# A change to a kernel

A Trainium2 kernel in raw Bass. Each change is traced through the code before it is run; then its result is given, and at the end why.

## The inputs

From the reference program:

~~~python
kernel_name = 'mk_conv_preact_d2_conv_nhwc256_f69d02'
~~~

The reference program's inputs, by name, type and shape:

~~~text
x: float32 [8, 64, 64, 256]
L0_conv_dw_w: float32 [3, 3, 1, 256]
L0_conv_dw_b: float32 [256]
L0_conv_om_w: float32 [256, 864]
L0_conv_om_b: float32 [864]
L0_conv_vp_w: float32 [256, 256]
L0_conv_vp_b: float32 [256]
L0_conv_op_w: float32 [256, 256]
L1_conv_kernel: float32 [3, 3, 256, 256]
L1_conv_bias: float32 [256]
~~~

## The kernel

This version passes the check below. Parts that the changes do not touch are left out, as marked.

~~~python
from contextlib import ExitStack
import concourse.bass as bass
import numpy as np
from concourse import mybir
F32 = mybir.dt.float32
BF16 = mybir.dt.bfloat16
ALU = mybir.AluOpType
ACT = mybir.ActivationFunctionType
AX_X = mybir.AxisListType.X
P = 128
H = W = 64
HW = H * W
C = 256
CH = C // P
G, GC = 32, 8
TAPS = 9
Q = P // G
QR = H // Q
SR = 4
STEPS = QR // SR
TOK = SR * W
WR = SR + 4
VR, VW = QR + 4, W + 4
D5 = 5
SHIFTS = D5 * D5
TB = TOK // P
PBUF = 4
AHEAD_BUF = PBUF - 2
# ... lines 29 to 37 stand in the diff
GROUP = C // 32
KROWS, CB = 3 * 32, P // 32
FARTHEST = H - 1
EPS = 1e-5
def at_least(eng, sem, value):
    if not isinstance(value, int) or value > 0:
        eng.wait_ge(sem, value)
def row_groups(j):
    return [0, 1] if j == 0 else [j + 1]
def value_units(j):
    return V_UNITS * len(row_groups(j))
def following(n, j):
    return (n, j + 1) if j < STEPS - 1 else (n + 1, 0)
def previous(n, j):
    return (n, j - 1) if j > 0 else (n - 1, STEPS - 1)
def is_step(n, j, m, i):
# ... lines 54 to 78 stand in the diff
def shares(count, part, parts):
    return range(count * part // parts, count * (part + 1) // parts)
def first_stats(nc, x, consts, tables):
    PIECES = 4
    SIZE = HW // PIECES
    with ExitStack() as ctx:
        sb = lambda name, shape, dt=F32: ctx.enter_context(nc.sbuf_tensor(name, shape, dt))
        sem = lambda name: ctx.enter_context(nc.semaphore(name))
# ... lines 87 to 91 left out
        with nc.Block() as block:
            @block.sync
            def _(sp):
                for h in range(CH):
                    for i in range(PIECES):
                        at = slice(SIZE * i, SIZE * (i + 1))
                        sp.dma_start(xt[:, h, at], x[0, P * h:P * h + P, at]).then_inc(x_loaded[PIECES * h + i], 16)
# ... lines 99 to 110 left out
def group_tables(nc, mv, consts, tables, NI, u):
    NS = NI * CH
    with ExitStack() as ctx:
        sb = lambda name, shape, dt=F32: ctx.enter_context(nc.sbuf_tensor(name, shape, dt))
        sem = lambda name: ctx.enter_context(nc.semaphore(name))
        mean = sb(u + "mean", [P, NS])
        var = sb(u + "var", [P, NS])
        ps = ctx.enter_context(nc.psum_tensor(u + "ps", [P, 2, 512], F32))
        v, pe_done, act_done = sem(u + "v"), sem(u + "pe"), sem(u + "act")
        with nc.Block() as block:
# ... lines 121 to 144 left out
                nc.tensor.matmul(ps[:, 0, 0:NS], consts["mean8"][:, :], mean[:, :],
                                 start=True, stop=True).then_inc(pe_done, 1)
                pe.wait_ge(v, 5)
                nc.tensor.matmul(ps[:, 1, 0:NS], consts["mean8"][:, :], var[:, :],
                                 start=True, stop=True).then_inc(pe_done, 1)
            @block.scalar
            def _(act):
                act.wait_ge(v, 6)
                nc.scalar.activation(var[:, :], var[:, :], ACT.Sqrt).then_inc(act_done, 1)
# ... lines 154 to 160 left out
    return [(2, 3, 2, 3)], [(0, 2, 0, 3), (2, 3, 0, 2)]
def layer0(nc, x, zeros, w_dram, x2, consts, tables, mv2, reach, NI):
    with ExitStack() as ctx:
# ... lines 164 to 171 stand in the diff
        over = sb("over", [P, 2, TOK], BF16)
        over_sum = sb("over_sum", [P, 2, TAPS])
        over_max = sb("over_max", [P, 1])
        mwy = sb("mwy", [P, 3, TOK])
        wsum = sb("wsum", [P, D5, D5, TOK])
        prod = sb("prod", [P, GC * TOK])
# ... lines 178 to 190 left out
        mean1 = sb("mean1", [P, CH])
        var1 = sb("var1", [P, CH])
        gmean = sb("gmean", [P, 2, CH])
        gn_tri = sb("gn_tri", [KROWS, 2, CB * 2, CH])
        omw = sb("omw", [P, CH, 27, G])
        vpw = sb("vpw", [P, CH, GC, G])
# ... lines 197 to 206 left out
        ps_bg = psum("ps_bg", [P, 2, 512])
        ps_add = psum("ps_add", [P, TB, GC, P])
        weights_loaded, diag_made, val_zero = sem("weights_loaded"), sem("diag_made"), sem("val_zero")
        win_loaded, win_normed = sem("win_loaded"), sem("win_normed")
# ... lines 211 to 213 left out
        bg_full, bg_free = sem("bg_full"), sem("bg_free")
# ... lines 215 to 220 left out
        x_ahead = [sem("x_ahead0"), sem("x_ahead1")]
        sums_made, gx_step = sem("sums_made"), sem("gx_step")
        gx_root = sem("gx_root")
# ... lines 224 to 235 stand in the diff
            if NI > 2:
                with eng.Fori(1, NI - 1) as n:
                    for j in range(STEPS):
# ... lines 239 to 245 left out
        def has_next(n):
            return not (isinstance(n, int) and n == NI - 1)
# ... lines 248 to 251 left out
        def image(v, n):
            return v[n] if isinstance(n, int) else v[bass.ds(n, 1)].rearrange("n p h r w -> p (n h) r w")
        def window_edge(q, j):
            lo = QR * q + SR * j - 2
            return max(0, -lo), WR - max(0, lo + WR - H)
        with nc.Block() as block:
            @block.sync
            def _(sp):
                def spread_scales(n):
                    sp.wait_ge(gx_step, gx_made(n))
                    for ky in range(3):
# ... lines 263 to 280 stand in the diff
                    for q in (2 * qp, 2 * qp + 1):
                        for ky in range(3):
                            r0 = QR * q + SR * j + ky - 1
                            lo, hi = max(0, -r0), min(SR, H - r0)
                            src = image(x_v, n)[:, h].rearrange("(c p) r w -> p c r w", p=32)
                            sp.dma_start(dst_all[32 * ky:32 * ky + 32, :, q, lo:hi, :], src[:, :, r0 + lo:r0 + hi, :])\
                                .then_inc(loaded, 16)
                    zero_rows = zeros[0:32].rearrange("p h r w -> p (h r) w")
                    if j == 0 and qp == 0:
                        sp.dma_start(dst_all[0:32, :, 0, 0, :], zero_rows).then_inc(loaded, 16)
                    elif j == STEPS - 1 and qp == 1:
                        sp.dma_start(dst_all[64:96, :, Q - 1, SR - 1, :], zero_rows).then_inc(loaded, 16)
                def store_x2(n, j):
                    s = STEPS * n + j
                    sp.wait_ge(stats2, 4 * (s + 1))
                    for q in (1, 2, 3, 0):
                        r0 = QR * q + SR * j
                        sp.dma_start(image(x2_v, n)[:, :, r0:r0 + SR, :],
# ... lines 299 to 304 stand in the diff
                for dst, name in ((dww, "dww3"), (eye3, "eye3"), (dwb, "dwb"), (omw, "omw"), (omb, "omb"), (vpw, "vpw"),
                                  (vpb, "vpb"), (opw, "opw_cg")):
                    sp.dma_start(dst[:], w_dram[name]).then_inc(weights_loaded, 16)
# ... lines 308 to 340 stand in the diff
            def _(pool):
# ... lines 342 to 351 stand in the diff
                    for q in range(Q):
                        r0 = QR * q + SR * j
                        nc.gpsimd.dma_start(xres[:, :, q, :].rearrange("p h (r w) -> p h r w", w=W),
                                            x_v[n][:, :, r0:r0 + SR, :], accum_op=ALU.add).then_inc(xres_added, 16)
                for n in range(NI):
                    for j in range(STEPS):
# ... lines 358 to 367 stand in the diff
                return n * 2 * sum(tri_loads(i, qp) for i in range(STEPS)) + 2 * sum(tri_loads(i, qp) for i in range(j)) \
# ... lines 369 to 376 stand in the diff
                    nc.scalar.activation(gn[:, j % 2, :, :], gx[:, :, :], ACT.Copy).then_inc(gn_kept, 1)
# ... lines 378 to 391 stand in the diff
                    last.then_inc(win_normed, 1)
                def normalise_tri(n, j, h, qp):
                    if tri_of(n, j, h) is tri_first:
                        act.wait_ge(tri_first_loaded[qp], 16 * tri_loads(j, qp))
                    else:
                        act.wait_ge(tri_loaded[qp], 16 * (tri_loads_before(n, j, h, qp) + tri_loads(j, qp)))
                    parts = [(0, KROWS, 2 * qp, 2 * qp + 2, 0, SR)]
                    if j == 0 and qp == 0:
                        parts = [(0, KROWS, 0, 1, 1, SR), (32, 64, 0, 1, 0, 1), (64, KROWS, 0, 1, 0, 1),
                                 (0, KROWS, 1, 2, 0, SR)]
                    elif j == STEPS - 1 and qp == 1:
                        parts = [(0, KROWS, Q - 2, Q - 1, 0, SR), (0, KROWS, Q - 1, Q, 0, SR - 1),
                                 (0, 64, Q - 1, Q, SR - 1, SR)]
                    for c in range(CB):
                        for p0, p1, q0, q1, r0, r1 in parts:
                            v = tri_of(n, j, h)[p0:p1, c, q0:q1, r0:r1, :]
# ... lines 408 to 421 stand in the diff
                        if g == 0:
                            parts = [(0, G, 2, SR), (G, 2 * G, 0, SR), (2 * G, P, 0, SR)]
                        elif g == STEPS:
                            parts = [(0, 2 * G, 0, SR), (2 * G, 3 * G, 0, SR), (3 * G, P, 0, 2)]
                        for p0, p1, r0, r1 in parts:
                            last = nc.scalar.activation(
                                val[p0:p1, c, SR * g + r0:SR * g + r1, 2:2 + W], src[p0:p1, r0:r1, :],
                                ACT.Identity, bias=vpb[p0:p1, c:c + 1])
                    last.then_inc(bg_free, 1)
                def hats(n, j, k):
                    t = (STEPS * n + j) * TAPS + k
                    par = (j + k) % 2
                    at_least(act, prod_done, t - 1)
                    for a in range(2):
# ... lines 436 to 438 left out
                        nc.scalar.activation(hat[:, par, a, 1, :], d, ACT.Abs, bias=b).then_inc(abs_done, 1)
                        nc.scalar.activation(hat[:, par, a, 0, :], d, ACT.Relu, bias=nb, scale=-1.0)
                        nc.scalar.activation(hat[:, par, a, 2, :], d, ACT.Relu, bias=b).then_inc(om_free, 1)
# ... lines 442 to 450 left out
                    nc.scalar.activation(hat[:, par, :, 1, :], hat[:, par, :, 1, :], ACT.Copy, bias=1.0,
                                         scale=-1.0).then_inc(hat_full, 1)
                def summed(s):
                    act.wait_ge(add_done, SHIFTS * (s + 1))
                    for tb in range(TB):
# ... lines 456 to 493 stand in the diff
                def step(n, j, first, last):
                    s = STEPS * n + j
# ... lines 496 to 542 stand in the diff
                    keep_x2(STEPS * NI - 1, u, at + BACK_UNITS + u, u % 2)
# ... lines 544 to 554 stand in the diff
                            out = ps_bg[32 * c:32 * c + 32, par, :].rearrange("p (q r w) -> p q r w", q=2, w=W)
                            src = tri_of(n, j, h)[:, c, 2 * qp:2 * qp + 2, :, o0 + kx - 1:o1 + kx - 1]
# ... lines 557 to 611 stand in the diff
                    if uv == 0:
                        at_least(pe, add_out, s)
                    for tb in range(TB):
                        for c in range(GC):
                            mm = nc.tensor.matmul(ps_add[:, tb, c, :], pv[:, (j + uv) % PBUF, c, P * tb:P * tb + P],
                                                  consts["ident"][:, :], start=uv == 0 and c % 4 == 0,
                                                  stop=uv == SHIFTS - 1, is_transpose=True, skip_group_check=True)
                    mm.then_inc(add_done, 1)
# ... lines 620 to 624 left out
                for k in range(2):
                    for i in range(3):
                        offsets(0, 0, k, i)
                def step(n, j, first, last):
                    s = STEPS * n + j
                    n1, j1 = following(n, j)
                    def add_next(k, i):
                        if k < SAMPLED and not first:
# ... lines 633 to 688 stand in the diff
                for v in (tri, tri_first):
                    nc.vector.memset(v[KROWS:P, :, :, :, :], 0.0).then_inc(val_zero, 1)
                for v in (val[:, :, :, 0:2], val[:, :, :, VW - 2:VW]):
# ... lines 692 to 695 left out
                dve.wait_ge(weights_loaded, WL)
# ... lines 697 to 703 left out
                def sums_ahead(n, j, half):
                    dve.wait_ge(x_ahead[half], 16 * (CH * n + j + 1))
                    for i in range(HW // 1024):
                        last = nc.vector.bn_stats(bs1[:, j, HW // 1024 * half + i, :], ahead[half][:, 512 * i:512 * i + 512])
                    last.then_inc(sums_made, 1)
                def scales_ahead(n, j, part):
                    def after(i, ins):
                        ins.then_inc(gx_step, 1)
                        dve.wait_ge(gx_step, GX_STEPS * n + 1 + i)
                    gm = gmean[:, 0, :]
                    if part == 0:
                        for h in range(CH):
                            nc.vector.bn_aggr(mv1[:, h, :], bs1[:, h, :, :]).then_inc(gx_step, 1)
# ... lines 717 to 729 stand in the diff
                        dve.wait_ge(gn_kept, 2 * STEPS * (n + 1))
                        after(9, nc.vector.reciprocal(gx[:, 0, :], var1[:, :]))
                        after(10, nc.vector.scalar_tensor_tensor(out=gx[:, 1, :], in0=gm, scalar=-1.0,
# ... lines 733 to 735 left out
                def mask_rows(n, j, k):
                    t, par = TAPS * (STEPS * n + j) + k, (j + k) % 2
# ... lines 738 to 745 left out
                def products(n, j, k):
# ... lines 747 to 756 left out
                    dve.wait_ge(mwy_done, TAPS * s + k + 1)
                    if k > 1:
                        dve.wait_ge(wadd_done, (TAPS - 1) * s + k - 1)
# ... lines 760 to 787 left out
                def statistics(n, j):
                    s = STEPS * n + j
                    dve.wait_ge(xres_added, 16 * Q * (s + 1))
                    for u in range(4):
                        oh, tb = u // 2, u % 2
                        nc.vector.bn_stats(bs2[:, oh, 2 * j + tb, :], xres[:, oh, 2 * tb:2 * tb + 2, :].rearrange("p q t -> p (q t)"))\
                            .then_inc(stats2, 1)
# ... lines 795 to 801 left out
                def reach_of(n, j):
# ... lines 803 to 806 left out
                    nc.vector.tensor_tensor(over_max[:, :], over_max[:, :], consts["scratch"][:, j % 2:j % 2 + 1], ALU.max)
                def step(n, j, first, last):
                    def multiply_next(k, i):
                        if k < SAMPLED and not first:
                            multiply(*previous(n, j), SAMPLES_AT[k][i])
                        elif k >= SAMPLED and i < len(SAMPLES_AT[k]):
# ... lines 813 to 819 stand in the diff
                            multiply_next(k, 1)
                        add_products(n, j, k)
                        if k + 1 < TAPS:
                            mask_rows(n, j, k + 1)
                            multiply_next(k, 1)
                        elif not last:
                            mask_rows(*following(n, j), 0)
                        if k == SCALES_AT[0] and has_means(n, j, NI):
                            dve.wait_ge(sums_made, CH * CH * (n + 1))
# ... lines 829 to 845 stand in the diff
                aggregate(NI - 1)
                dve.wait_ge(mv_kept, NI)
                nc.vector.tensor_copy(reach[:, :], over_max[:, :]).then_inc(over_done, 1)
                dve.wait_ge(over_done, STEPS * NI + 1)
def layer0_any_offset(nc, x, w_dram, x2, consts, tables, mv2, reach, NI):
# ... lines 851 to 854 left out
    with ExitStack() as ctx:
        sb = lambda name, shape, dt=F32: ctx.enter_context(nc.sbuf_tensor(name, shape, dt))
        sem = lambda name: ctx.enter_context(nc.semaphore(name))
        xi = sb("g_x", [P, CH, HW])
        xpad = sb("g_xpad", [P, CH, H + 2, W + 2])
        xdw = sb("g_xdw", [P, CH, HW])
# ... lines 861 to 877 left out
        vpw = sb("g_vpw", [P, CH, C])
# ... lines 879 to 885 left out
        ps = ctx.enter_context(nc.psum_tensor("g_ps", [P, 8, CT], F32))
# ... lines 887 to 1114 left out
def layer1(nc, x2, w_dram, out, consts, tables, NI):
# ... lines 1116 to 1120 left out
    with ExitStack() as ctx:
        sb = lambda name, shape, dt=F32: ctx.enter_context(nc.sbuf_tensor(name, shape, dt))
        sem = lambda name: ctx.enter_context(nc.semaphore(name))
# ... lines 1124 to 1140 left out
        ps_alpha = ctx.enter_context(nc.psum_tensor("ps_alpha", [P, 512], F32))
# ... lines 1142 to 1366 left out
def layout(inputs, NI=8):
# ... lines 1368 to 1370 left out
    mean8 = np.kron(np.eye(P // GC), np.full((GC, GC), 1.0 / GC)).astype(np.float32)
# ... lines 1372 to 1393 left out
def program(nc, d, out, NI=8):
    x2 = nc.dram_tensor("x2", (NI, C, HW), F32, kind="Internal").ap()
    with ExitStack() as ctx:
        sb = lambda name, shape, dt=F32: ctx.enter_context(nc.sbuf_tensor(name, shape, dt))
        consts = {"ident": sb("ident", [P, P]), "mean8": sb("mean8", [P, P]),
                  "minus1": sb("minus1", [P, 1]), "scratch": sb("scratch", [P, 2])}
# ... lines 1400 to 1432 left out
~~~

## The check

Each version is built for the chip and then run in the instruction-level simulator with its race detector on. The run must end, and the outputs must be finite and agree with the reference within bounds. A version can fail by a data race, a semaphore race, a deadlock, NaN or inf, wrong values, a read of memory that it has not written, or a refusal by the build. The simulator fills memory that was never written with NaN and refuses most reads of bytes that still belong to an earlier tile. The race detector takes semaphore waits and drains, with what follows from them, as order. Queue order serves between TensorE's matmuls and transposes, except in the row-tile case below; on another engine it does not order a compute instruction's write after an earlier compute instruction's read, whatever the distance. It also counts as data races, when nothing orders them, two engines on one PSUM bank and 32-partition quadrant, reads included; two matmuls from different row tiles of one tiling mode into one bank and quadrant; and two Pool instructions in which different Q7 cores both read or both write the same 16 partitions, the cores being counted from each operand's start partition. A wait on an engine's compute instruction covers its earlier compute instructions. Most reads of SBUF or PSUM bytes last written under another tensor's name are refused, padding included.

## Change 1, to the kernel above

~~~diff
--- before.py
+++ after.py
@@ -29,9 +29,6 @@
 DW_UNITS = 4
 V_UNITS = GC // 2
 BACK_UNITS = PJ_UNITS = 4
-MEAN_UNITS = 4
-STEP_UNITS = V_UNITS + BACK_UNITS + PJ_UNITS + DW_UNITS
-BG_IMG = STEPS * STEP_UNITS + V_UNITS + MEAN_UNITS
 FIRST_UNITS = 2 * V_UNITS + DW_UNITS
 SAMPLES_AT = [(13, 14, 15), (16, 17, 18), (19, 20, 21), (22, 23, 24), (0, 1), (2, 3), (4, 5, 6), (7, 8, 9), (10, 11, 12)]
 SAMPLED = 4
@@ -54,25 +51,26 @@
     return isinstance(n, int) and (n, j) == (m, i)
 def has_means(n, j, NI):
     return j == STEPS - 2 and not (isinstance(n, int) and n == NI - 1)
-def next_values(n, j, NI):
-    return 0 if is_step(n, j, NI - 1, STEPS - 1) else value_units(following(n, j)[1])
+def units_of(n, j, NI):
+    first, last, means = is_step(n, j, 0, 0), is_step(n, j, NI - 1, STEPS - 1), has_means(n, j, NI)
+    nv = 0 if last else value_units(following(n, j)[1])
+    def values(part):
+        return [f"value{i}" for i in shares(nv, part, 4)]
+    def only(present, kind, units):
+        return [f"{kind}{i}" for i in units] if present else []
+    return only(not last, "dw", (0, 1)) + only(means, "mean", (0, 0)) + only(not last, "dw", (2, 3)) + values(0) \
+        + only(not first, "back", range(4)) + only(means, "mean", (1, 1)) + values(1) + only(not first, "project", range(4)) \
+        + values(2) + values(3)
 def step_unit(n, j, NI):
     if isinstance(n, int) and n == 0:
-        return FIRST_UNITS + j * STEP_UNITS - (BACK_UNITS + PJ_UNITS if j > 0 else 0) + (MEAN_UNITS if j > STEPS - 2 else 0)
-    at = n * BG_IMG + FIRST_UNITS - BACK_UNITS - PJ_UNITS + j * STEP_UNITS
-    return at + (MEAN_UNITS if j > STEPS - 2 and has_means(n, STEPS - 2, NI) else 0)
-def value_unit(n, j, i, NI):
-    return step_unit(n, j, NI) + i + (MEAN_UNITS // 2 if i >= 1 and has_means(n, j, NI) else 0)
-def mean_unit(n, j, i, NI):
-    return step_unit(n, j, NI) + 1 if i == 0 else back_unit(n, j, BACK_UNITS, NI)
-def back_unit(n, j, u, NI):
-    return value_unit(n, j, next_values(n, j, NI), NI) + u
-def pj_unit(n, j, u, NI):
-    return back_unit(n, j, BACK_UNITS, NI) + (MEAN_UNITS // 2 if has_means(n, j, NI) else 0) + u
-def dw_unit(n, j, u, NI):
-    return value_unit(n, j, next_values(n, j, NI), NI) + u if is_step(n, j, 0, 0) else pj_unit(n, j, PJ_UNITS, NI) + u
-def bank(unit_of, n, j, i, NI):
-    return unit_of(n if isinstance(n, int) else 1, j, i, NI) % 2
+        return FIRST_UNITS + sum(len(units_of(0, i, NI)) for i in range(j))
+    image = sum(len(units_of(1, i, NI)) for i in range(STEPS))
+    at = step_unit(0, STEPS - 1, NI) + len(units_of(0, STEPS - 1, NI)) - image
+    return n * image + at + sum(len(units_of(n, i, NI)) for i in range(j))
+def unit(n, j, name, NI):
+    return step_unit(n, j, NI) + units_of(n, j, NI).index(name)
+def bank(n, j, name, NI):
+    return unit(n if isinstance(n, int) else 1, j, name, NI) % 2
 def last_tap(uv):
     u, v = uv // D5, uv % D5
     return 3 * min(u, 2) + min(v, 2)
@@ -164,8 +162,8 @@
         sb = lambda name, shape, dt=F32: ctx.enter_context(nc.sbuf_tensor(name, shape, dt))
         psum = lambda name, shape: ctx.enter_context(nc.psum_tensor(name, shape, F32))
         sem = lambda name: ctx.enter_context(nc.semaphore(name))
-        win = sb("win", [P, CH, Q, WR, W])
-        xdw = sb("xdw", [P, CH, Q, TOK])
+        win = sb("win", [P, CH, Q, SR, W])
+        xdw = sb("xdw", [P, 2, CH, Q, TOK])
         val = sb("val", [P, GC, VR, VW])
         hat = sb("hat", [P, 2, 2, 3, TOK])
         msk = sb("msk", [P, 2, TOK])
@@ -224,12 +222,13 @@
         GX_STEPS = 11
         x2_stored, over_done, aggr2 = sem("x2_stored"), sem("over_done"), sem("aggr2")
         mv_kept = sem("mv_kept")
-        WL = 16 * 9
-        VALUES_AT = [1, 2, 3, 4]
+        WL = 16 * 10
+        VALUES_AT = [4, 5, 7, 8]
+        DW_AT = [0, 1, 2, 3]
         MEANS_AT = [2, 5]
-        SCALES_AT = [0, 3, 6, 7]
-        BACK_AT, PROJECT_AT, STATS_AT = 4, 5, 8
-        AHEAD_AT = [7, 8]
+        SCALES_AT = [1, 3, 6, 7]
+        BACK_AT, PROJECT_AT = 4, [5, 5, 6, 6]
+        AHEAD_AT = 7
         def steps_of_images(eng, step):
             for j in range(STEPS):
                 step(0, j, j == 0, False)
@@ -263,18 +262,12 @@
                         for c in range(CB):
                             sp.dma_start(gx_tri[32 * ky:32 * ky + 32, c, :, :], gx[32 * c:32 * c + 32, :, :])\
                                 .then_inc(gn_spread, 16)
-                def load_window(n, j):
+                def load_window(n, g):
                     for q in range(Q):
-                        lo, hi = window_edge(q, j)
-                        if j > 0:
-                            lo = SR
-                        r0 = QR * q + SR * j - 2
+                        r0 = QR * q + SR * g - 2
+                        lo, hi = max(0, -r0), min(SR, H - r0)
                         sp.dma_start(win[:, :, q, lo:hi, :], image(x_v, n)[:, :, r0 + lo:r0 + hi, :])\
                             .then_inc(win_loaded, 16)
-                    if j == 0:
-                        sp.dma_start(win[:, :, 0, 0:2, :], zeros).then_inc(win_loaded, 16)
-                    elif j == STEPS - 1:
-                        sp.dma_start(win[:, :, Q - 1, WR - 2:WR, :], zeros).then_inc(win_loaded, 16)
                 def load_tri(n, j, h, qp):
                     dst_all = tri_of(n, j, h)
                     loaded = (tri_first_loaded if dst_all is tri_first else tri_loaded)[qp]
@@ -299,6 +292,7 @@
                                      xres[:, :, q, :].rearrange("p h (r w) -> p h r w", w=W))\
                             .then_inc(x2_stored, 16)
                 spread_scales(0)
+                sp.dma_start(win[:, :, 0, 0:2, :], zeros).then_inc(weights_loaded, 16)
                 load_window(0, 0)
                 load_tri(0, 0, 0, 0)
                 load_tri(0, 0, 0, 1)
@@ -308,33 +302,36 @@
                 sp.dma_start(consts["ident"][:, :], w_dram["ident"]).then_inc(weights_loaded, 16)
                 load_tri(0, 0, 1, 0)
                 load_tri(0, 0, 1, 1)
-                sp.wait_ge(bg_full, 2 * V_UNITS)
+                sp.wait_ge(bg_full, V_UNITS)
                 load_window(0, 1)
                 for qp in range(2):
                     sp.wait_ge(bg_full, 2 * V_UNITS + qp + 1)
                     load_tri(0, 1, 0, qp)
                 def step(n, j, first, last):
                     if last:
-                        store_x2(*previous(n, j))
+                        store_x2(*previous(*previous(n, j)))
                         return
                     n1, j1 = following(n, j)
                     n2, j2 = following(n1, j1)
                     more = not (isinstance(n, int) and n == NI - 1 and j >= STEPS - 2)
+                    sp.wait_ge(bg_full, step_unit(n, j, NI))
+                    load_window(n1, row_groups(j1)[0])
+                    for qp in range(2):
+                        sp.wait_ge(bg_full, unit(n, j, f"dw{qp}", NI) + 1)
+                        load_tri(n1, j1, 1, qp)
+                    if not is_step(n, j, 0, 0) and not is_step(n, j, 0, 1):
+                        store_x2(*previous(*previous(n, j)))
                     if more:
-                        sp.wait_ge(bg_full, value_unit(n, j, value_units(j1), NI))
-                        load_window(n2, j2)
-                    for qp in range(2):
-                        sp.wait_ge(bg_full, dw_unit(n, j, qp, NI) + 1)
-                        load_tri(n1, j1, 1, qp)
+                        for qp in range(2):
+                            sp.wait_ge(bg_full, unit(n, j, f"dw{2 + qp}", NI) + 1)
+                            load_tri(n2, j2, 0, qp)
+                    if j1 == 0:
+                        sp.wait_ge(bg_full, unit(n, j, f"value{V_UNITS - 1}", NI) + 1)
+                        load_window(n1, 1)
                     if j == STEPS - 2 and has_next(n):
                         spread_scales(n + 1)
-                    if more:
-                        for qp in range(2):
-                            sp.wait_ge(bg_full, dw_unit(n, j, 2 + qp, NI) + 1)
-                            load_tri(n2, j2, 0, qp)
-                    if not first:
-                        store_x2(*previous(n, j))
                 steps_of_images(sp, step)
+                store_x2(NI - 1, STEPS - 2)
                 store_x2(NI - 1, STEPS - 1)
                 sp.wait_ge(x2_stored, 16 * Q * STEPS * NI)
             @block.gpsimd
@@ -342,10 +339,10 @@
                 def load_ahead(n, j):
                     src = x_v[n + 1][:, j].rearrange("p r w -> p (r w)")
                     if (n, j) != (0, 0):
-                        pool.wait_ge(bg_full, back_unit(n, j, BACK_UNITS, NI))
+                        pool.wait_ge(bg_full, unit(n, j, "back3", NI) + 1)
                     nc.gpsimd.dma_start(ahead[0], src[:, 0:HW // 2]).then_inc(x_ahead[0], 16)
                     if (n, j) != (0, 0):
-                        pool.wait_ge(bg_full, pj_unit(n, j, PJ_UNITS, NI))
+                        pool.wait_ge(bg_full, unit(n, j, "project3", NI) + 1)
                     nc.gpsimd.dma_start(ahead[1], src[:, HW // 2:HW]).then_inc(x_ahead[1], 16)
                 def add_residual(n, j, units):
                     pool.wait_ge(bg_free, units)
@@ -358,10 +355,10 @@
                         if j < CH and n < NI - 1:
                             load_ahead(n, j)
                         if (n, j) != (0, 0):
-                            add_residual(*previous(n, j), pj_unit(n, j, PJ_UNITS, NI))
-                add_residual(NI - 1, STEPS - 1, pj_unit(NI - 1, STEPS - 1, PJ_UNITS, NI) + BACK_UNITS + PJ_UNITS)
-            def loads_before(n, j):
-                return n * (STEPS * Q + 2) + j * Q + (1 if j > 0 else 0)
+                            add_residual(*previous(n, j), unit(n, j, "project3", NI) + 1)
+                add_residual(NI - 1, STEPS - 1, unit(NI - 1, STEPS - 1, "project3", NI) + 1 + BACK_UNITS + PJ_UNITS)
+            def loads_before(n, j, part):
+                return n * (STEPS + 1) * Q + (0 if j == 0 else (j + 1) * Q) + part * Q
             def tri_loads(j, qp):
                 return 3 * Q // 2 + (1 if (j, qp) in ((0, 0), (STEPS - 1, 1)) else 0)
             def tri_loads_before(n, j, h, qp):
@@ -369,8 +366,7 @@
                     + h * tri_loads(j, qp) - (0 if isinstance(n, int) and (n, j) == (0, 0) else tri_loads(0, qp))
             @block.scalar
             def _(act):
-                def normalise(n, j):
-                    n_loads = Q + (1 if j in (0, STEPS - 1) else 0)
+                def keep_scales(n, j):
                     if j == 0:
                         act.wait_ge(gx_step, gx_made(n))
                         act.wait_ge(gn_spread, 16 * 3 * CB * (n + 1))
@@ -378,14 +374,16 @@
                     nc.scalar.activation(gn_tri[:, j % 2, :, :], gx_tri[:, :, :, :].rearrange("p c s n -> p (c s) n"),
                                          ACT.Copy).then_inc(gn_kept, 1)
                     act.wait_ge(gn_kept, 2 * (STEPS * n + j + 1))
-                    act.wait_ge(win_loaded, 16 * (loads_before(n, j) + n_loads))
+                def normalise(n, j, part):
+                    g = row_groups(j)[part]
+                    act.wait_ge(win_loaded, 16 * (loads_before(n, j, part) + Q))
                     for h in range(CH):
                         scale, shift = gn[:, j % 2, 0, h:h + 1], gn[:, j % 2, 1, h:h + 1]
-                        parts = [(0, Q, SR, WR)]
-                        if j == 0:
-                            parts = [(0, 1, 2, WR), (1, Q, 0, WR)]
-                        elif j == STEPS - 1:
-                            parts = [(0, Q - 1, SR, WR), (Q - 1, Q, SR, WR - 2)]
+                        parts = [(0, Q, 0, SR)]
+                        if g == 0:
+                            parts = [(0, 1, 2, SR), (1, Q, 0, SR)]
+                        elif g == STEPS:
+                            parts = [(0, Q - 1, 0, SR), (Q - 1, Q, 0, 2)]
                         for q0, q1, r0, r1 in parts:
                             v = win[:, h, q0:q1, r0:r1, :]
                             last = nc.scalar.activation(v, v, ACT.Identity, bias=shift, scale=scale)
@@ -408,14 +406,14 @@
                             last = nc.scalar.activation(v, v, ACT.Identity, bias=gn_tri[p0:p1, j % 2, 2 * c + 1, h:h + 1],
                                                         scale=gn_tri[p0:p1, j % 2, 2 * c, h:h + 1])
                     last.then_inc(tri_normed, 1)
-                def keep_depthwise(u, unit, par):
+                def keep_depthwise(j, u, at, par):
                     h, qp = u // 2, u % 2
-                    act.wait_ge(bg_full, unit + 1)
-                    nc.scalar.activation(xdw[:, h, 2 * qp:2 * qp + 2, :], ps_bg[:, par, :], ACT.Identity,
+                    act.wait_ge(bg_full, at + 1)
+                    nc.scalar.activation(xdw[:, j % 2, h, 2 * qp:2 * qp + 2, :], ps_bg[:, par, :], ACT.Identity,
                                          bias=dwb[:, h:h + 1]).then_inc(bg_free, 1)
-                def keep_values(j, i, unit, par):
+                def keep_values(j, i, at, par):
                     g, cp = row_groups(j)[i // V_UNITS], i % V_UNITS
-                    act.wait_ge(bg_full, unit + 1)
+                    act.wait_ge(bg_full, at + 1)
                     for c in (2 * cp, 2 * cp + 1):
                         src = ps_bg[:, par, (c % 2) * TOK:(c % 2 + 1) * TOK].rearrange("p (r w) -> p r w", w=W)
                         parts = [(0, P, 0, SR)]
@@ -456,38 +454,41 @@
                         last = nc.scalar.activation(acc[:, tb, :, :, :].rearrange("p q c g -> p c q g"),
                                                     ps_add[:, tb, :, :].rearrange("p c (q g) -> p c q g", q=Q), ACT.Copy)
                     last.then_inc(add_out, 1)
-                def keep_back(u, unit, par):
+                def keep_back(u, at, par):
                     h, qp = u // 2, u % 2
-                    act.wait_ge(bg_full, unit + 1)
+                    act.wait_ge(bg_full, at + 1)
                     nc.scalar.activation(acc_t[:, h, 2 * TOK * qp:2 * TOK * (qp + 1)], ps_bg[:, par, :],
                                          ACT.Copy).then_inc(bg_free, 1)
-                def keep_x2(s, u, unit, par):
+                def keep_x2(s, u, at, par):
                     oh, tb = u // 2, u % 2
                     if u == 0:
                         at_least(act, x2_stored, 16 * Q * s)
-                    act.wait_ge(bg_full, unit + 1)
+                    act.wait_ge(bg_full, at + 1)
                     nc.scalar.activation(xres[:, oh, 2 * tb:2 * tb + 2, :].rearrange("p q t -> p (q t)"),
                                          ps_bg[:, par, :], ACT.Copy).then_inc(bg_free, 1)
                 def keep_mean(n, j, i):
-                    unit = mean_unit(n, j, i, NI)
-                    act.wait_ge(bg_full, unit + 2)
-                    nc.scalar.activation(gmean[:, i, :], ps_bg[:, bank(mean_unit, n, j, i, NI), 0:CH], ACT.Copy)\
+                    act.wait_ge(bg_full, unit(n, j, f"mean{i}", NI) + 2)
+                    nc.scalar.activation(gmean[:, i, :], ps_bg[:, bank(n, j, f"mean{i}", NI), 0:CH], ACT.Copy)\
                         .then_inc(bg_free, 2)
-                normalise(0, 0)
+                keep_scales(0, 0)
+                normalise(0, 0, 0)
                 act.wait_ge(val_zero, 6)
                 for qp in range(2):
                     normalise_tri(0, 0, 0, qp)
                 act.wait_ge(weights_loaded, WL)
                 nc.scalar.mul(nomb[:, :], omb[:, :], -1.0).then_inc(abs_done, 1)
                 act.wait_ge(abs_done, 1)
-                for i in range(value_units(0)):
+                for i in range(V_UNITS):
+                    keep_values(0, i, i, i % 2)
+                normalise(0, 0, 1)
+                for i in range(V_UNITS, 2 * V_UNITS):
                     keep_values(0, i, i, i % 2)
                 for qp in range(2):
                     normalise_tri(0, 0, 1, qp)
                 for u in range(DW_UNITS):
-                    keep_depthwise(u, 2 * V_UNITS + u, u % 2)
+                    keep_depthwise(0, u, 2 * V_UNITS + u, u % 2)
                 hats(0, 0, 0)
-                normalise(0, 1)
+                keep_scales(0, 1)
                 hats(0, 0, 1)
                 for qp in range(2):
                     normalise_tri(0, 1, 0, qp)
@@ -496,47 +497,48 @@
                     n1, j1 = following(n, j)
                     n2, j2 = following(n1, j1)
                     more = not (isinstance(n, int) and n == NI - 1 and j >= STEPS - 2)
+                    def place(name):
+                        return unit(n, j, name, NI), bank(n, j, name, NI)
                     for k in range(TAPS):
                         if k == BACK_AT and not first:
-                            summed_ahead(n, j)
+                            if j in (1, 2) and has_next(n):
+                                act.wait_ge(sums_made, CH * CH * n + CH * j)
                             summed(s - 1)
                         if k in MEANS_AT and has_means(n, j, NI):
                             keep_mean(n, j, MEANS_AT.index(k))
+                        if k in DW_AT and not last:
+                            u = DW_AT.index(k)
+                            keep_depthwise(j1, u, *place(f"dw{u}"))
                         if k in VALUES_AT and not last:
                             for i in shares(value_units(j1), VALUES_AT.index(k), len(VALUES_AT)):
-                                keep_values(j1, i, value_unit(n, j, i, NI), bank(value_unit, n, j, i, NI))
+                                keep_values(j1, i, *place(f"value{i}"))
                         if k == BACK_AT and not first:
                             for u in range(BACK_UNITS):
-                                keep_back(u, back_unit(n, j, u, NI), bank(back_unit, n, j, u, NI))
-                        if k == PROJECT_AT and not first:
+                                keep_back(u, *place(f"back{u}"))
+                        if k in PROJECT_AT and not first:
                             for u in range(PJ_UNITS):
-                                keep_x2(s - 1, u, pj_unit(n, j, u, NI), bank(pj_unit, n, j, u, NI))
+                                if PROJECT_AT[u] == k:
+                                    keep_x2(s - 1, u, *place(f"project{u}"))
                         if k + 2 < TAPS:
                             hats(n, j, k + 2)
-                        if k == 6 and not last:
-                            for u in range(2):
-                                keep_depthwise(u, dw_unit(n, j, u, NI), bank(dw_unit, n, j, u, NI))
-                        if k == 7 and not last:
-                            if has_means(n, j, NI):
-                                act.wait_ge(gx_step, GX_STEPS * n + 9)
-                                nc.scalar.activation(var1[:, :], var1[:, :], ACT.Sqrt).then_inc(gx_root, 1)
+                        elif not last:
+                            hats(n1, j1, k + 2 - TAPS)
+                        if k in DW_AT[0:2] and not last:
+                            normalise_tri(n1, j1, 1, DW_AT.index(k))
+                        if k == 2 and not last:
+                            normalise(n1, j1, 0)
+                        if k == 6 and not last and j1 == 0:
+                            normalise(n1, j1, 1)
+                        if k == 7 and has_means(n, j, NI):
+                            act.wait_ge(gx_step, GX_STEPS * n + 9)
+                            nc.scalar.activation(var1[:, :], var1[:, :], ACT.Sqrt).then_inc(gx_root, 1)
+                        if k == 8 and more:
+                            keep_scales(n2, j2)
                             for qp in range(2):
-                                normalise_tri(n1, j1, 1, qp)
-                                keep_depthwise(2 + qp, dw_unit(n, j, 2 + qp, NI), bank(dw_unit, n, j, 2 + qp, NI))
-                        if k == 8 and not last:
-                            hats(n1, j1, 0)
-                            if more:
-                                normalise(n2, j2)
-                            hats(n1, j1, 1)
-                            if more:
-                                for qp in range(2):
-                                    normalise_tri(n2, j2, 0, qp)
-                def summed_ahead(n, j):
-                    if j in (1, 2) and has_next(n):
-                        act.wait_ge(sums_made, CH * CH * n + CH * j)
+                                normalise_tri(n2, j2, 0, qp)
                 steps_of_images(act, step)
                 summed(STEPS * NI - 1)
-                at = pj_unit(NI - 1, STEPS - 1, PJ_UNITS, NI)
+                at = unit(NI - 1, STEPS - 1, "project3", NI) + 1
                 for u in range(BACK_UNITS):
                     keep_back(u, at + u, u % 2)
                 for u in range(PJ_UNITS):
@@ -544,11 +546,11 @@
             @block.tensor
             def _(pe):
                 pe.wait_ge(weights_loaded, WL)
-                def depthwise(n, j, u, unit, par):
+                def depthwise(n, j, u, at, par):
                     h, qp = u // 2, u % 2
                     s = STEPS * n + j
                     pe.wait_ge(tri_normed, DW_UNITS * s + u + 1)
-                    pe.wait_ge(bg_free, unit - 1)
+                    pe.wait_ge(bg_free, at - 1)
                     for kx in (1, 0, 2):
                         o0, o1 = max(0, 1 - kx), W - max(0, kx - 1)
                         for c in range(CB):
@@ -557,55 +559,56 @@
                             mm = nc.tensor.matmul(out[:, :, :, o0:o1], diag[:, h, c, kx, :], src,
                                                   start=kx == 1, stop=kx == 2)
                     mm.then_inc(bg_full, 1)
-                def values(n, j, i, unit, par):
+                def values(n, j, i, at, par):
                     g, cp = row_groups(j)[i // V_UNITS], i % V_UNITS
-                    r0 = 0 if g == 0 else SR
-                    if i == 0:
-                        pe.wait_ge(win_normed, STEPS * n + j + 1)
-                    at_least(pe, bg_free, unit - 1)
+                    if i % V_UNITS == 0:
+                        pe.wait_ge(win_normed, (STEPS + 1) * n + g + 1)
+                    at_least(pe, bg_free, at - 1)
                     for ci in range(2):
                         for h in range(CH):
                             for q in range(Q):
                                 mm = nc.tensor.matmul(ps_bg[G * q:G * q + G, par, ci * TOK:(ci + 1) * TOK],
-                                                      vpw[:, h, 2 * cp + ci, :], win[:, h, q, r0:r0 + SR, :],
+                                                      vpw[:, h, 2 * cp + ci, :], win[:, h, q, :, :],
                                                       start=h == 0, stop=h == CH - 1)
                     mm.then_inc(bg_full, 1)
                 def offsets(n, j, k, i):
                     t = (STEPS * n + j) * TAPS + k
                     par = (j + k) % 2
                     if i == 0 and k == 0:
-                        pe.wait_ge(bg_free, FIRST_UNITS if is_step(n, j, 0, 0) else dw_unit(*previous(n, j), DW_UNITS, NI))
+                        pe.wait_ge(bg_free, FIRST_UNITS if is_step(n, j, 0, 0) else unit(*previous(n, j), "dw3", NI) + 1)
                     at_least(pe, om_free, 3 * t + i - 1)
                     comp = (2 * k, 2 * k + 1, 18 + k)[i]
                     for h in range(CH):
                         for q in range(Q):
                             mm = nc.tensor.matmul(ps_om[G * q:G * q + G, (par + i) % 2, 0:TOK], omw[:, h, comp, :],
-                                                  xdw[:, h, q, :], start=h == 0, stop=h == CH - 1)
+                                                  xdw[:, j % 2, h, q, :], start=h == 0, stop=h == CH - 1)
                     mm.then_inc(om_full, 1)
-                def turn_back(s, u, unit, par):
+                def turn_back(s, u, at, par):
                     h, qp = u // 2, u % 2
                     if u == 0:
                         pe.wait_ge(add_out, s + 1)
-                    pe.wait_ge(bg_free, unit - 1)
+                    pe.wait_ge(bg_free, at - 1)
                     for i in range(2):
                         for tb in range(TB):
-                            at = TOK * i + P * tb
-                            mm = nc.tensor.matmul(ps_bg[:, par, at:at + P],
+                            t0 = TOK * i + P * tb
+                            mm = nc.tensor.matmul(ps_bg[:, par, t0:t0 + P],
                                                   acc[:, tb, 2 * qp + i, GC // CH * h:GC // CH * (h + 1), :]
                                                   .rearrange("p c g -> p (c g)"),
                                                   consts["ident"][:, :], start=True, stop=True, is_transpose=True)
                     mm.then_inc(bg_full, 1)
-                def project(u, unit, par):
+                def project(u, at, par, back):
                     oh, tb = u // 2, u % 2
-                    pe.wait_ge(bg_free, unit - u if u < 2 else unit - 1)
+                    if u == 0:
+                        pe.wait_ge(bg_free, back + 1)
+                    pe.wait_ge(bg_free, at - 1)
                     for h in range(CH):
                         mm = nc.tensor.matmul(ps_bg[:, par, :], opw[:, h, P * oh:P * oh + P],
                                               acc_t[:, h, 512 * tb:512 * tb + 512], start=h == 0, stop=h == CH - 1)
                     mm.then_inc(bg_full, 1)
                 def group_mean(n, j, i, src):
                     pe.wait_ge(gx_step, GX_STEPS * n + (4, 8)[i])
-                    pe.wait_ge(bg_free, mean_unit(n, j, i, NI))
-                    nc.tensor.matmul(ps_bg[:, bank(mean_unit, n, j, i, NI), 0:CH], consts["mean8"][:, :], src[:, :],
+                    pe.wait_ge(bg_free, unit(n, j, f"mean{i}", NI))
+                    nc.tensor.matmul(ps_bg[:, bank(n, j, f"mean{i}", NI), 0:CH], consts["mean8"][:, :], src[:, :],
                                      start=True, stop=True).then_inc(bg_full, 2)
                 def add(s, j, uv):
                     pe.wait_ge(pv_full, SHIFTS * s + uv + 1)
@@ -633,56 +636,45 @@
                             add(s - 1, j - 1, SAMPLES_AT[k][i])
                         elif k >= SAMPLED and i < len(SAMPLES_AT[k]):
                             add(s, j, SAMPLES_AT[k][i])
-                    def dw(u):
-                        if not last:
-                            depthwise(n1, j1, u, dw_unit(n, j, u, NI), bank(dw_unit, n, j, u, NI))
-                    for k in range(TAPS - 2):
-                        offsets(n, j, k + 2, 0)
-                        offsets(n, j, k + 2, 1)
+                    def place(name):
+                        return unit(n, j, name, NI), bank(n, j, name, NI)
+                    for k in range(TAPS):
+                        if k + 2 < TAPS:
+                            ahead_of = (n, j, k + 2)
+                        else:
+                            ahead_of = None if last else (n1, j1, k + 2 - TAPS)
+                        if ahead_of:
+                            offsets(*ahead_of, 0)
+                            offsets(*ahead_of, 1)
                         if k in MEANS_AT and has_means(n, j, NI):
                             group_mean(n, j, MEANS_AT.index(k), (mean1, var1)[MEANS_AT.index(k)])
                         if k in VALUES_AT and not last:
                             for i in shares(value_units(j1), VALUES_AT.index(k), len(VALUES_AT)):
-                                values(n1, j1, i, value_unit(n, j, i, NI), bank(value_unit, n, j, i, NI))
+                                values(n1, j1, i, *place(f"value{i}"))
                         if k == BACK_AT and not first:
                             for u in range(BACK_UNITS):
-                                turn_back(s - 1, u, back_unit(n, j, u, NI), bank(back_unit, n, j, u, NI))
-                        if k == PROJECT_AT and not first:
+                                turn_back(s - 1, u, *place(f"back{u}"))
+                        add_next(k, 0)
+                        if ahead_of:
+                            offsets(*ahead_of, 2)
+                        if k in DW_AT and not last:
+                            u = DW_AT.index(k)
+                            depthwise(n1, j1, u, *place(f"dw{u}"))
+                        if k in PROJECT_AT and not first:
                             for u in range(PJ_UNITS):
-                                project(u, pj_unit(n, j, u, NI), bank(pj_unit, n, j, u, NI))
-                        add_next(k, 0)
-                        offsets(n, j, k + 2, 2)
-                        if k == 6:
-                            dw(0)
+                                if PROJECT_AT[u] == k:
+                                    project(u, *place(f"project{u}"), unit(n, j, "back3", NI))
                         add_next(k, 1)
-                        if k == 6:
-                            dw(1)
                         add_next(k, 2)
-                    add_next(7, 0)
-                    dw(2)
-                    add_next(7, 1)
-                    dw(3)
-                    add_next(7, 2)
-                    if not last:
-                        for i in range(3):
-                            offsets(n1, j1, 0, i)
-                    add_next(8, 0)
-                    if not last:
-                        offsets(n1, j1, 1, 0)
-                        offsets(n1, j1, 1, 1)
-                    add_next(8, 1)
-                    if not last:
-                        offsets(n1, j1, 1, 2)
-                    add_next(8, 2)
                 steps_of_images(pe, step)
                 for k in range(SAMPLED):
                     for uv in SAMPLES_AT[k]:
                         add(STEPS * NI - 1, STEPS - 1, uv)
-                at = pj_unit(NI - 1, STEPS - 1, PJ_UNITS, NI)
+                at = unit(NI - 1, STEPS - 1, "project3", NI) + 1
                 for u in range(BACK_UNITS):
                     turn_back(STEPS * NI - 1, u, at + u, u % 2)
                 for u in range(PJ_UNITS):
-                    project(u, at + BACK_UNITS + u, u % 2)
+                    project(u, at + BACK_UNITS + u, u % 2, at + BACK_UNITS - 1)
             @block.vector
             def _(dve):
                 nc.vector.tensor_copy(gx[:, :, :], tables[:, 0:2, 0:CH]).then_inc(gx_step, 1)
@@ -717,13 +709,13 @@
                         dve.wait_ge(gx_step, GX_STEPS * n + 1 + CH)
                         after(3, nc.vector.tensor_copy(mean1[:, :], mv1[:, :, 0]))
                     elif part == 1:
-                        dve.wait_ge(bg_free, mean_unit(n, j, 0, NI) + 2)
+                        dve.wait_ge(bg_free, unit(n, j, "mean0", NI) + 2)
                         after(4, nc.vector.tensor_tensor(mean1[:, :], mean1[:, :], gm, ALU.subtract))
                         after(5, nc.vector.tensor_tensor(mean1[:, :], mean1[:, :], mean1[:, :], ALU.mult))
                         after(6, nc.vector.tensor_tensor(var1[:, :], mv1[:, :, 1], mean1[:, :], ALU.add))
                         nc.vector.nop().then_inc(gx_step, 1)
                     elif part == 2:
-                        dve.wait_ge(bg_free, mean_unit(n, j, 1, NI) + 2)
+                        dve.wait_ge(bg_free, unit(n, j, "mean1", NI) + 2)
                         after(8, nc.vector.tensor_scalar(var1[:, :], gmean[:, 1, :], EPS, None, ALU.add))
                     else:
                         dve.wait_ge(gx_root, n + 1)
@@ -813,7 +805,7 @@
                             multiply(n, j, SAMPLES_AT[k][i])
                     for k in range(TAPS):
                         products(n, j, k)
-                        if k == STATS_AT:
+                        if k == TAPS - 1:
                             reach_of(n, j)
                         multiply_next(k, 0)
                         if k == TAPS - 1:
@@ -829,17 +821,20 @@
                         multiply_next(k, 2)
                         if k in SCALES_AT and has_means(n, j, NI):
                             scales_ahead(n, j, SCALES_AT.index(k))
-                        if k in AHEAD_AT and j < CH and has_next(n):
-                            sums_ahead(n, j, AHEAD_AT.index(k))
-                        if k == 0 and j == 1 and not (isinstance(n, int) and n == 0):
+                        if k == AHEAD_AT and j < CH and has_next(n):
+                            sums_ahead(n, j, 0)
+                        if k == 0 and j in (1, 2) and has_next(n):
+                            sums_ahead(n, j - 1, 1)
+                        if k == 0 and not is_step(n, j, 0, 0) and not is_step(n, j, 0, 1):
+                            statistics(*previous(*previous(n, j)))
+                        if k == 1 and j == 1 and not (isinstance(n, int) and n == 0):
                             aggregate(n - 1)
-                        if k == STATS_AT and not first:
-                            statistics(*previous(n, j))
                 mask_rows(0, 0, 0)
                 steps_of_images(dve, step)
                 for k in range(SAMPLED):
                     for uv in SAMPLES_AT[k]:
                         multiply(NI - 1, STEPS - 1, uv)
+                statistics(NI - 1, STEPS - 2)
                 statistics(NI - 1, STEPS - 1)
                 dve.wait_ge(stats2, 4 * STEPS * NI)
                 dve.wait_ge(mv_kept, NI - 1)
~~~

### Trace

1. Hunks in diff order.
- Unit bookkeeping: one list `units_of` replaces the formulas; `unit`, `bank` and `step_unit` derive from it.
- `win` goes from WR to SR rows; `xdw` gains a leading 2.
- WL becomes 16*10; new VALUES_AT, DW_AT, SCALES_AT, PROJECT_AT, AHEAD_AT.
- SP: one window load per row group; zeros loaded once on `weights_loaded`; x2 stores one step later.
- Pool: waits re-expressed with `unit`; `loads_before` gains `part`.
- ACT: `keep_scales` split from `normalise`; depthwise copies at k 0 to 3, before `hats`.
- PE: `offsets` reads `xdw[:, j % 2]`; depthwise at k 0 to 3, after `offsets(*ahead_of, 2)`.
- DVE: sums, statistics and aggregate shifted.

2. Unit numbers. FIRST_UNITS = 8 + 4 = 12. Step (0,0) has dw 4 + values 4 = 8; (0,1) has 16; (0,2) has 20 with two mean pairs; (0,3) has 20. The image sum is 64 for n=0 and 16+16+20+20 = 72 for a middle image. Every step length is even, so `bank` with n taken as 1 gives the right parity. For n=1, `image + at` = 12+64 = 76, which continues the count. PE emission order is dw0, dw1, mean0, dw2, dw3, value share 0, back, mean1, share 1, project, shares 2 and 3. That is the order of the list.

3. Space. `win` falls from 2*4*8*64*4 = 16384 bytes to 8192; `xdw` rises from 8192 to 16384. The sum is unchanged.

4. Does the smaller `win` get read unwritten? For group 0, q=0, rows 0:2 come from the `zeros` DMA; eight weight loads, ident and this one make 10, which matches `WL = 16 * 10`, and PE starts with `pe.wait_ge(weights_loaded, WL)`. Later stale rows are finite, and `keep_values` writes only rows 2:SR for g=0 at q=0 and 0:2 for g=STEPS at q=3. `load_window(0, 1)` follows `sp.wait_ge(bg_full, V_UNITS)`, so PE has read group 0 by then. Counts: `(STEPS + 1) * n + g + 1` on `win_normed` agrees with one increment per group, and `loads_before` for j=1 gives 2Q, after groups 0 and 1. No fault here.

5. Prelude on ACT and PE. ACT copies values 0 to 3, normalises group 1, copies values 4 to 7, normalises both h=1 halves and copies dw 0 to 3. It then issues `hats(0, 0, 0)`, `keep_scales(0, 1)`, `hats(0, 0, 1)` and the (0,1) tri normalisation. PE offsets for taps 0 and 1 then run. When `step(0, 0)` begins, ACT has issued hats for taps t=0 and t=1 only.

6. Question: in step (0,0), k=0, can ACT and PE both proceed, given that the depthwise copy now stands before `hats`? PE issues, in this order: `offsets(*ahead_of, 0)` and `offsets(*ahead_of, 1)` with ahead_of = (0,0,2); no means, values or back at k=0; `add_next(0, 0)`, which does nothing because first is true and k < SAMPLED; then `offsets(*ahead_of, 2)`; only then `depthwise(n1, j1, u, *place(f"dw{u}"))` with u=0.

7. The waits in those offsets are `at_least(pe, om_free, 3 * t + i - 1)`. With t=2: i=0 needs 5, i=1 needs 6, i=2 needs 7. Three offset outputs per tap alternate over two banks of `ps_om`. Taps 0 and 1 hold six outputs, hence six releases. The seventh must come from tap 2 itself, output i=0, since i=2 reuses its bank.

8. Who makes the seventh release? In `hats`, inside `for a in range(2):`, the line `nc.scalar.activation(hat[:, par, a, 2, :], d, ACT.Relu, bias=b).then_inc(om_free, 1)` releases one output per a. For tap 2 this is `hats(0, 0, 2)`, issued in ACT's k=0 by `if k + 2 < TAPS: hats(n, j, k + 2)`. Lines 442 to 450, where the third release is likely to stand, are left out, but it belongs to an output of the same tap, and tap 2's third output is not yet produced.

9. What does ACT do before that call at k=0? BACK_AT, MEANS_AT and VALUES_AT do not match. `if k in DW_AT and not last:` matches with u=0: `keep_depthwise(j1, u, *place(f"dw{u}"))`. It executes `act.wait_ge(bg_full, at + 1)` with at = unit(0,0,"dw0") = 12, so bg_full must reach 13. The prelude made 12. The thirteenth is `mm.then_inc(bg_full, 1)` in `depthwise`, unit dw0.

10. The cycle: ACT waits for bg_full 13 before `hats(0, 0, 2)`. PE waits for om_free 7 inside `offsets(0, 0, 2, 2)` before `depthwise` dw0. om_free 7 comes only from `hats(0, 0, 2)`. Both waits sit in in-order instruction streams, and PE's reordering, which the Trainium skill limits to pulling weight loads ahead, does not move a blocked matmul's successors past it. In the passing code the copies at k=6 stood after `hats(n, j, k + 2)`, and `dw(0)` after the third offset, so the two orders agreed.

11. Could DVE or SP supply either count? bg_full is raised only by PE in the printed code, and the `om_free` line sits in ACT's `hats`. Any mask reader of tap 2 needs the output PE has not written. DVE then stops for want of tap 2, and SP stops at dw0's bg_full.

12. The same pattern recurs at k=1 to 3, and at k=5 and 6 for `project`, which also moved behind the third offset while `keep_x2` stays ahead of `hats`. Values, back and means are safe: PE issues them before `offsets(*ahead_of, 2)`.

13. Remaining places, briefly. `xdw[:, j1 % 2]` is rewritten only after a bg_full wait that follows all older offsets. `keep_x2(s - 1)` waits 16*Q*(s-1) stores, and SP stores s-2 early in step s. `sums_ahead(n, j - 1, 1)` at k=0 precedes the k=1 wait on `sums_made`. `mean0` at k=2 follows part 0 at k=1. `keep_scales` at k=8 follows part 3 at k=7. The inside of `aggregate` is left out. None of these fails before step 10.

14. Forecast: the run stops in step (0,0), tap 0, on every schedule, with ACT in `keep_depthwise` and PE in `offsets(0, 0, 2, 2)`. No race or wrong value is expected to be met earlier, so the failure should be a deadlock.

Verdict before the run: it deadlocks (chance of passing: 4 in 100).

### Result

The version deadlocked.

~~~text
DeadlockException: Deadlock detected!
simulate(): machine quiescent with 39 timeline(s) still parked — deadlock:
  Core 0: PE waits for ACT, ACT waits for PE.
  The program has branches, so an instruction said to be still to come may never run.
  Core 0: PE is stuck at I-53
~~~

## Trying a fix

Step 10 names this fault: the message's mutual wait of PE and ACT is its cycle, `om_free` 7 against `bg_full` 13. Step 12 finds the twin at `project` and `keep_x2`. ACT's copies must follow `hats`, matching the PE order that the change chose.

~~~diff
--- before.py
+++ after.py
@@ -507,7 +507,4 @@
                         if k in MEANS_AT and has_means(n, j, NI):
                             keep_mean(n, j, MEANS_AT.index(k))
-                        if k in DW_AT and not last:
-                            u = DW_AT.index(k)
-                            keep_depthwise(j1, u, *place(f"dw{u}"))
                         if k in VALUES_AT and not last:
                             for i in shares(value_units(j1), VALUES_AT.index(k), len(VALUES_AT)):
@@ -516,12 +513,15 @@
                             for u in range(BACK_UNITS):
                                 keep_back(u, *place(f"back{u}"))
+                        if k + 2 < TAPS:
+                            hats(n, j, k + 2)
+                        elif not last:
+                            hats(n1, j1, k + 2 - TAPS)
+                        if k in DW_AT and not last:
+                            u = DW_AT.index(k)
+                            keep_depthwise(j1, u, *place(f"dw{u}"))
                         if k in PROJECT_AT and not first:
                             for u in range(PJ_UNITS):
                                 if PROJECT_AT[u] == k:
                                     keep_x2(s - 1, u, *place(f"project{u}"))
-                        if k + 2 < TAPS:
-                            hats(n, j, k + 2)
-                        elif not last:
-                            hats(n1, j1, k + 2 - TAPS)
                         if k in DW_AT[0:2] and not last:
                             normalise_tri(n1, j1, 1, DW_AT.index(k))
~~~

`hats` now frees the offset bank before ACT waits for the depthwise or projection unit, so PE's third offset can pass. The unit order stays that of `units_of`, and `normalise_tri` still follows the copy at the same tap. Counts and space are unchanged. The remaining risk is a race that the stop in step (0,0) hid, in the moved statistics, the stores or a left-out line. Chance of passing: 82 in 100.

The patched version passed the check.

The run confirms that the orders now agree and the moves pass together; it was not made on a chip. The message names the two engines; the counts `om_free` 7 and `bg_full` 13 come from the code. The patch cures the cycle. ACT's depthwise and `keep_x2` copies now stand behind `hats`; apart from their place before `hats` within the tap, the change is kept. That place is forced only while PE's order is kept: PE could instead issue that work before its third offset, which was not run. The `project` half was not tested alone.

## Why change 1 failed

Each engine meets its waits in stream order, so two engines deadlock when each waits for work that the other issues only behind its own wait. Before the change the pairs agreed in both places: `keep_depthwise` stood after `hats(n, j, k + 2)` as `dw(0)` stood after the third offset, and `project` came before that offset. A chip would hang too, since the Trainium skill lists unsatisfiable semaphore waits as a cause of hangs.

The trace in hindsight. Steps 6 to 10 decided it, and they hold. Step 8 partly rested on left-out lines for the third release of each tap, and step 13 left the inside of `aggregate` open.

The second place, in step 12, was not reached in the failing run. The patched version's pass settles the doubts of step 13 for the simulator.

To carry over. When work is moved on an engine that exchanges work with another, lay the streams side by side, across taps as well as within one. Check that the increments a wait needs are not issued behind anything that waits, directly or through a third engine, on work that stands after that wait.
